# Sparsemax cross-attention with residual, layer norm and a cosine-sine magnitude layer

A Trainium2 kernel in raw Bass, and a series of changes to it. Each change is traced through the code, then its result is given.

Each engine runs a first pass, a `Fori` loop of middle passes and a last pass; a pass computes scores and values for one batch and queries and keys for the next, while the attention output, layer norm and feed-forward part of the batch before are finished. PE writes the two slots of `work` in a fixed order and ACT empties them, counted by `work_full`, while DVE finds the sparsemax thresholds, checks row sums and refines the heads that have a failing row. The buffer `att` is written by ACT with the attention output, overwritten by DVE in `tail2` with the final result, and then read by SP's `store`. Ordering between engines comes from semaphores with absolute counts, and within one engine from program order plus waits.

## The inputs

The reference program's inputs, by name, type and shape:

~~~text
x: float32 [8, 100, 512]
ctx_1024: float32 [8, 722, 512]
L0_xattn_Wq: float32 [512, 512]
L0_xattn_bq: float32 [512]
L0_xattn_Wk: float32 [512, 512]
L0_xattn_bk: float32 [512]
L0_xattn_Wv: float32 [512, 512]
L0_xattn_bv: float32 [512]
L0_xattn_Wo: float32 [512, 512]
L0_xattn_bo: float32 [512]
L0_ffn_theta: float32 [512, 512]
L0_ffn_phi: float32 [512, 512]
L0_ffn_theta_noise: float32 [512, 512]
L0_ffn_phi_noise: float32 [512, 512]
~~~

## The kernel

This version passes the check below.

~~~python
from contextlib import ExitStack
import concourse.bass as bass
from concourse import mybir
F32 = mybir.dt.float32
BF16 = mybir.dt.bfloat16
I32 = mybir.dt.int32
ALU = mybir.AluOpType
ACT = mybir.ActivationFunctionType
AX = mybir.AxisListType.X
P = 128
TWO_PI = 6.283185307179586
TWO_PI_HI = 6.28125
TWO_PI_LO = TWO_PI - TWO_PI_HI
ROUND = 1.5 * 2.0 ** 23
PI_BELOW = 3.1415925
LN_EPS = 1e-5
SUM_TOL = 1e-5
TOP = 40
PIECES = 12
NEWTON_MAX = 28
LOWEST = -3.0e38
class Ring:
    def __init__(self, per_pass):
        self.n, self.per_pass, self.passes = 0, per_pass, 0
    def take(self):
        n = self.n
        self.n += 1
        return n % 2, n, n + self.passes * self.per_pass if self.per_pass else n
def build_kernel(nc, x, ctx_in, Wq, bq, Wk, bk, Wv, bv, Wo, bo, theta, phi, theta_noise, phi_noise, out):
    B, L, D = x.shape
    N = ctx_in.shape[1]
    H = 16
    DH = D // H
    DC = D // P
    G = H // DC
    NC = -(-N // P)
    LAST = N - (NC - 1) * P
    HALF = N // 2
    TH = NC // 2 * L
    SCALE = float(DH) ** -0.5
    NCAND = 8 * PIECES
    cuts = [N * i // PIECES for i in range(PIECES + 1)]
    USES = H + 1 + NC // 2 + 1 + 1 + NC // 2 + 1 + DC
    assert D == DC * P and H == DC * G and N == 2 * HALF and NC % 2 == 0 and USES % 2 == 0
    es = ExitStack()
    with es:
        def sb(name, shape, dt=F32):
            return es.enter_context(nc.sbuf_tensor(name, shape, dt))
        def sem(name):
            return es.enter_context(nc.semaphore(name))
        wq, wk, wv, wo = (sb(n, [P, DC, D]) for n in ("wq", "wk", "wv", "wo"))
        wcos, wsin = sb("wcos", [P, DC, D]), sb("wsin", [P, DC, D])
        ctx_nat = sb("ctx_nat", [P, NC, D])
        ctxT = sb("ctxT", [P, DC, NC * P])
        kT = sb("kT", [P, DC, N])
        v = sb("v", [P, NC, D])
        S = sb("S", [P, H, NC * P])
        pT = sb("pT", [P, G, NC * L])
        qz = sb("qz", [P, DC, G, L])
        q_raw = sb("q_raw", [P, DC, L])
        aT = sb("aT", [P, DC, L])
        xT, x2T = sb("xT", [P, DC, L]), sb("x2T", [P, DC, L])
        ident = sb("ident", [P, P])
        ones = sb("ones", [P, 1])
        bk_c, bq_c, bv_c = sb("bk_c", [P, DC]), sb("bq_c", [P, DC]), sb("bv_c", [P, DC])
        bo_b = sb("bo_b", [L, D])
        xq, xr, xn, x1, x2n, att = (sb(n, [L, D]) for n in ("xq", "xr", "xn", "x1", "x2n", "att"))
        sq = sb("sq", [L, 2, D])
        cand = sb("cand", [L, G, NCAND])
        top = sb("top", [L, G, TOP])
        topz, csum, gk = (sb(n, [L, G, TOP]) for n in ("topz", "csum", "gk"))
        chain0, inv_k = sb("chain0", [L, G, TOP]), sb("inv_k", [L, G, TOP])
        g_max = sb("g_max", [L, G])
        neg_tau = sb("neg_tau", [L, H])
        row_sum = sb("row_sum", [L, H])
        flag = sb("flag", [L, G])
        flag_i = sb("flag_i", [1, G], I32)
        again = sb("again", [P, 32])
        againT = sb("againT", [P, 32])
        again_m = sb("again_m", [P, 1])
        again_i = sb("again_i", [P, 1], I32)
        count, inv_count, total, delta = (sb(n, [L, 1]) for n in ("count", "inv_count", "total", "delta"))
        eps_t = sb("eps_t", [L, 1])
        eps_c = eps_t[:, :]
        scratch = sb("scratch", [L, N], BF16)
        st1, mv1, sd1 = sb("st1", [L, 6]), sb("mv1", [L, 2]), sb("sd1", [L, 2])
        st2, mv2, sd2 = sb("st2", [L, 6]), sb("mv2", [L, 2]), sb("sd2", [L, 2])
        work = es.enter_context(nc.psum_tensor("work", [P, 2, 2, 512], F32))
        tps = es.enter_context(nc.psum_tensor("tps", [P, 2, 512], F32))
        mix_bank = es.enter_context(nc.psum_tensor("mix_bank", [P, 512], F32))
        flag_bank = es.enter_context(nc.psum_tensor("flag_bank", [P, 512], F32))
        mix_ps, flag_ps = mix_bank[:, 0:L], flag_bank[0:1, 0:G]
        in_ctx, in_xq, in_xr = sem("in_ctx"), sem("in_xq"), sem("in_xr")
        in_wk, in_wq, in_wv, in_wo = sem("in_wk"), sem("in_wq"), sem("in_wv"), sem("in_wo")
        in_bias, in_angle = sem("in_bias"), sem("in_angle")
        stored, store_seen = sem("stored"), sem("store_seen")
        pad_zero, ident0, const_ready, bq_scaled = (sem("pad_zero"), sem("ident0"), sem("const_ready"), sem("bq_scaled"))
        dve_const, angle_step = sem("dve_const"), sem("angle_step")
        angle_ready, ffn_w = sem("angle_ready"), sem("ffn_w")
        work_full = sem("work_full")
        xT_ready, q_raw_ready, qz_ready = (sem(n) for n in ("xT_ready", "q_raw_ready", "qz_ready"))
        ctxT_ready, k_ready, v_ready = sem("ctxT_ready"), sem("k_ready"), sem("v_ready")
        s_ready, tau_ready, relu_done = sem("s_ready"), sem("tau_ready"), sem("relu_done")
        flag_ready, flag_sum, verified = sem("flag_ready"), sem("flag_sum"), sem("verified")
        pT_full, pT_ready, mix_full, mix_read = (sem(n) for n in ("pT_full", "pT_ready", "mix_full", "mix_read"))
        att_ready, x1_ready, res_ready = (sem(n) for n in ("att_ready", "x1_ready", "res_ready"))
        find, tau_step, check_step, fix = sem("find"), sem("tau_step"), sem("check_step"), sem("fix")
        scores_seen = sem("scores_seen")
        ln1_stat, ln1_sd, ln1_step, xn_ready = (sem(n) for n in ("ln1_stat", "ln1_sd", "ln1_step", "xn_ready"))
        ln2_stat, ln2_sd, ln2_step, x2n_ready = (sem(n) for n in ("ln2_stat", "ln2_sd", "ln2_step", "x2n_ready"))
        x2T_ready, sq_ready, sqsum_ready, root_ready, y_ready = (
            sem(n) for n in ("x2T_ready", "sq_ready", "sqsum_ready", "root_ready", "y_ready"))
        block = es.enter_context(nc.Block())
        def passes(eng, one_pass, ring=None):
            one_pass(0, True, False)
            if ring:
                ring.passes = 0
                start = ring.n
            with eng.Fori(1, B - 1) as b:
                if ring:
                    ring.passes = b - 1
                one_pass(b, False, False)
            if ring:
                ring.passes = 0
                assert ring.n - start == ring.per_pass
                ring.n = start + (B - 2) * ring.per_pass
            one_pass(B - 1, False, True)
        @block.sync
        def _(sp):
            def load_ctx(b):
                sp.wait_ge(ctxT_ready, NC // 2 * b)
                src = ctx_in[bass.ds(b, 1), :, :]
                sp.dma_start(ctx_nat[:, 0:NC - 1, :],
                             src[:, 0:(NC - 1) * P, :].rearrange("a (c p) d -> p (a c) d", p=P)).then_inc(in_ctx, 16)
                sp.dma_start(ctx_nat[0:LAST, NC - 1, :],
                             src[:, (NC - 1) * P:N, :].rearrange("a p d -> p (a d)")).then_inc(in_ctx, 16)
            def load_x(buf, b, done):
                sp.dma_start(buf[:, :], x[bass.ds(b, 1), :, :].rearrange("a l d -> l (a d)")).then_inc(done, 16)
            def weight(dst, src, done):
                sp.dma_start(dst, src.rearrange("(c p) n -> p c n", p=P)).then_inc(done, 16)
            load_x(xq, 0, in_xq)
            sp.wait_ge(pad_zero, 1)
            load_ctx(0)
            for dst, src in ((bq_c, bq), (bk_c, bk), (bv_c, bv)):
                sp.dma_start(dst[:, :], src.rearrange("(m p) -> p m", p=P),
                             allow_slow_non_contiguous=True).then_inc(in_bias, 16)
            sp.dma_start(bo_b[:, :], bo.rearrange("(a n) -> a n", a=1).broadcast_to([L, D])).then_inc(in_bias, 16)
            weight(wq[:, :, :], Wq, in_wq)
            weight(wk[:, :, :], Wk, in_wk)
            weight(wcos[:, :, :], theta, in_angle)
            weight(v[:, 0:DC, :], theta_noise, in_angle)
            weight(wsin[:, :, :], phi, in_angle)
            weight(wo[:, :, :], Wo, in_wo)
            weight(wv[:, :, :], Wv, in_wv)
            sp.wait_ge(angle_step, 1)
            weight(v[:, 0:DC, :], phi_noise, in_angle)
            def one_pass(b, first, last):
                if not last:
                    sp.wait_ge(xn_ready, b + 1)
                    load_x(xq, b + 1, in_xq)
                if first:
                    load_x(xr, 0, in_xr)
                else:
                    sp.wait_ge(x1_ready, b)
                    load_x(xr, b, in_xr)
                if not last:
                    load_ctx(b + 1)
                if not first:
                    store(b - 1)
                    sp.wait_ge(stored, 16 * b)
                    sp.sem_inc(store_seen, 1)
            def store(b):
                sp.wait_ge(y_ready, b + 1)
                sp.dma_start(out[bass.ds(b, 1), :, :].rearrange("a l d -> l (a d)"), att[:, :]).then_inc(stored, 16)
            passes(sp, one_pass)
            store(B - 1)
            sp.wait_ge(stored, 16 * B)
        @block.gpsimd
        def _(pool):
            pool.memset(ctx_nat[64:P, NC - 1, :], 0.0).then_inc(pad_zero, 1)
            pool.wait_ge(pad_zero, 1)
            pool.memset(S[:, :, N:NC * P], 0.0).then_inc(pad_zero, 1)
            pool.wait_ge(pad_zero, 2)
            pool.memset(ident[:, :], 0.0).then_inc(ident0, 1)
            pool.wait_ge(ident0, 1)
            pool.affine_select(out=ident[:, :], in_=ident[:, :], compare_op=ALU.not_equal, fill=1.0,
                               base=0, pattern=[[-1, P]], channel_multiplier=1).then_inc(const_ready, 1)
            pool.wait_ge(const_ready, 1)
            pool.memset(ones[:, :], 1.0).then_inc(const_ready, 1)
            pool.wait_ge(const_ready, 2)
            pool.memset(qz[:, :, :, :], 0.0).then_inc(const_ready, 1)
            pool.wait_ge(const_ready, 3)
            pool.wait_ge(in_bias, 64)
            pool.tensor_scalar(bq_c[:, :], bq_c[:, :], SCALE, None, ALU.mult).then_inc(bq_scaled, 1)
            pool.wait_ge(bq_scaled, 1)
            def pad_q(b):
                pool.wait_ge(q_raw_ready, b + 1)
                for j in range(G):
                    r = slice(DH * j, DH * (j + 1))
                    pool.tensor_tensor(qz[r, :, j, :], q_raw[r, :, :],
                                       bq_c[r, :].rearrange("p (m a) -> p m a", a=1).broadcast_to([DH, DC, L]),
                                       ALU.add).then_inc(qz_ready, 1)
                    pool.wait_ge(qz_ready, G * b + j + 1)
            def residual(b):
                pool.wait_ge(in_xr, 16 * (b + 1))
                pool.tensor_tensor(xr[:, :], xr[:, :], bo_b[:, :], ALU.add).then_inc(res_ready, 1)
                pool.wait_ge(res_ready, b + 1)
            pad_q(0)
            def one_pass(b, first, last):
                if not first:
                    pass
                if not last:
                    residual(b)
                    pad_q(b + 1)
                else:
                    residual(b)
            passes(pool, one_pass)
        @block.tensor
        def _(pe):
            ring = Ring(USES)
            def take():
                return work[:, ring.take()[0], :, :]
            def transpose_x(src, psum):
                for c in range(DC):
                    last = nc.tensor.transpose(psum[:, c * L:(c + 1) * L], src[:, c * P:(c + 1) * P], ident[0:L, 0:L])
                return last
            def project(psum, lhs, w):
                for c in range(DC):
                    last = nc.tensor.matmul(psum, lhs(c), w(c), start=(c == 0), stop=(c == DC - 1))
                return last
            def q_of(b):
                pe.wait_ge(xT_ready, b + 1)
                pe.wait_ge(v_ready, NC // 2 * b)
                buf = take()
                for m in range(DC):
                    last = project(buf[:, 0, m * L:(m + 1) * L],
                                   lambda c: wq[:, c, m * P:(m + 1) * P], lambda c: xT[:, c, :])
                last.then_inc(work_full, 1)
            def transpose_ctx(b, x2T_before):
                pe.wait_ge(in_ctx, 32 * (b + 1))
                for i in range(NC // 2):
                    if i == 0:
                        pe.wait_ge(x2T_ready, x2T_before)
                    elif i == 1:
                        pe.wait_ge(q_raw_ready, b + 1)
                    else:
                        pe.wait_ge(ctxT_ready, NC // 2 * b + i - 1)
                    buf = take()
                    for j in range(2):
                        for c in range(DC):
                            last = nc.tensor.transpose(buf[:, j, c * P:(c + 1) * P],
                                                       ctx_nat[:, 2 * i + j, c * P:(c + 1) * P], ident[:, :])
                    last.then_inc(work_full, 1)
            def k_of(b, m, squares_before):
                if m == 0:
                    pe.wait_ge(ctxT_ready, NC // 2 * (b + 1))
                elif m == 1:
                    pe.wait_ge(sq_ready, squares_before)
                else:
                    pe.wait_ge(k_ready, DC * b + m - 1)
                buf = take()
                for half in range(2):
                    last = project(buf[:, half, 0:HALF], lambda c: wk[:, c, m * P:(m + 1) * P],
                                   lambda c: ctxT[:, c, half * HALF:(half + 1) * HALF])
                last.then_inc(work_full, 1)
            def v_of(b, i, first, last_pass):
                if i == 0:
                    pe.wait_ge(s_ready, H * (b + 1))
                elif i == 1:
                    if not first:
                        pe.wait_ge(att_ready, b)
                    if not last_pass:
                        pe.wait_ge(xT_ready, b + 2)
                else:
                    pe.wait_ge(v_ready, NC // 2 * b + i - 1)
                buf = take()
                for j in range(2):
                    kc = 2 * i + j
                    last = project(buf[:, j, :], lambda c: ctxT[:, c, kc * P:(kc + 1) * P], lambda c: wv[:, c, :])
                last.then_inc(work_full, 1)
            def scores(b, h):
                if h == 0:
                    pe.wait_ge(k_ready, DC * (b + 1))
                elif h >= 2:
                    pe.wait_ge(s_ready, H * b + h - 1)
                buf = take()
                for half in range(2):
                    last = nc.tensor.matmul(buf[0:L, half, 0:HALF], qz[:, h // G, h % G, :],
                                            kT[:, h // G, half * HALF:(half + 1) * HALF], start=True, stop=True)
                last.then_inc(work_full, 1)
            def transpose_p(b, g):
                pe.wait_ge(verified, DC * b + g + 1)
                for i in range(2 * G):
                    h, half = G * g + i // 2, i % 2
                    if i >= 2:
                        pe.wait_ge(pT_ready, 2 * H * b + 2 * G * g + i - 1)
                    for c in range(NC // 2):
                        kc = half * NC // 2 + c
                        last = nc.tensor.transpose(tps[:, half, c * L:(c + 1) * L],
                                                   S[0:L, h, kc * P:(kc + 1) * P], ident[0:L, 0:L])
                    last.then_inc(pT_full, 1)
            def mix(b, g):
                pe.wait_ge(pT_ready, 2 * (H * b + G * (g + 1)))
                if g == 0:
                    pe.wait_ge(v_ready, NC // 2 * (b + 1))
                else:
                    pe.wait_ge(mix_read, DC * b + g)
                for kc in range(NC):
                    for j in range(G):
                        h = G * g + j
                        last = nc.tensor.matmul(mix_ps[DH * j:DH * (j + 1), :], v[:, kc, DH * h:DH * (h + 1)],
                                                pT[:, j, kc * L:(kc + 1) * L],
                                                start=(kc == 0), stop=(kc == NC - 1))
                last.then_inc(mix_full, 1)
            def sum_flags(b, g):
                pe.wait_ge(flag_ready, DC * b + g + 1)
                nc.tensor.matmul(flag_ps, ones[0:L, :], flag[:, :], start=True, stop=True).then_inc(flag_sum, 1)
            def o_of(b, buf):
                pe.wait_ge(mix_read, DC * (b + 1))
                return project(buf[0:L, 0, :], lambda c: aT[:, c, :], lambda c: wo[:, c, :])
            def xT_of(b, buf):
                pe.wait_ge(xn_ready, b + 1)
                return transpose_x(xn, buf[:, 1, :])
            def x2T_of(b, sem_before, value):
                pe.wait_ge(sem_before, value)
                pe.wait_ge(x2n_ready, b + 1)
                transpose_x(x2n, take()[:, 0, :]).then_inc(work_full, 1)
            def ffn_of(b, sem_before, value):
                pe.wait_ge(sem_before, value)
                pe.wait_ge(x2T_ready, b + 1)
                buf = take()
                project(buf[0:L, 0, :], lambda c: x2T[:, c, :], lambda c: wcos[:, c, :])
                project(buf[0:L, 1, :], lambda c: x2T[:, c, :], lambda c: wsin[:, c, :]).then_inc(work_full, 1)
            pe.wait_ge(const_ready, 3)
            xT_of(0, take()).then_inc(work_full, 1)
            pe.wait_ge(in_wq, 16)
            q_of(0)
            transpose_ctx(0, 0)
            pe.wait_ge(in_wk, 16)
            for m in range(DC):
                k_of(0, m, 0)
            pe.wait_ge(in_wo, 16)
            pe.wait_ge(in_wv, 16)
            def one_pass(b, first, last):
                pe.wait_ge(qz_ready, G * (b + 1))
                for g in range(DC):
                    if not first:
                        transpose_p(b - 1, g)
                        if g == 0:
                            sum_flags(b - 1, DC - 1)
                        mix(b - 1, g)
                    for j in range(G):
                        scores(b, G * g + j)
                pe.wait_ge(s_ready, H * (b + 1) - 1)
                buf = take()
                if not first:
                    end = o_of(b - 1, buf)
                if not last:
                    end = xT_of(b + 1, buf)
                end.then_inc(work_full, 1)
                for i in range(NC // 2):
                    v_of(b, i, first, last)
                sum_flags(b, 0)
                if not first:
                    x2T_of(b - 1, v_ready, NC // 2 * b + 2)
                if not last:
                    q_of(b + 1)
                sum_flags(b, 1)
                if not last:
                    transpose_ctx(b + 1, 0 if first else b)
                if not first:
                    pe.wait_ge(ffn_w, 2)
                    if last:
                        ffn_of(b - 1, v_ready, NC // 2 * (b + 1))
                    else:
                        ffn_of(b - 1, ctxT_ready, NC // 2 * (b + 1) + 2)
                if not last:
                    k_of(b + 1, 0, 0)
                    k_of(b + 1, 1, 0 if first else b)
                sum_flags(b, 2)
                if not last:
                    k_of(b + 1, 2, 0)
                    k_of(b + 1, 3, 0)
            passes(pe, one_pass, ring)
            b = B - 1
            for g in range(DC):
                transpose_p(b, g)
                if g == 0:
                    sum_flags(b, DC - 1)
                mix(b, g)
            pe.wait_ge(x2T_ready, b)
            o_of(b, take()).then_inc(work_full, 1)
            x2T_of(b, sq_ready, b)
            ffn_of(b, att_ready, b + 1)
        @block.scalar
        def _(act):
            ring = Ring(USES)
            def empty():
                slot, n, count_now = ring.take()
                act.wait_ge(work_full, count_now + 1)
                return work[:, slot, :, :]
            def copy(dst, src, **kw):
                return nc.scalar.activation(dst, src, ACT.Copy, **kw)
            def q_of(b):
                copy(q_raw[:, :, :], empty()[:, 0, 0:DC * L].rearrange("p (m l) -> p m l", m=DC),
                     scale=SCALE).then_inc(q_raw_ready, 1)
            def ctxT_of(b, i):
                dst = ctxT[:, :, 2 * i * P:2 * (i + 1) * P].rearrange("p c (j k) -> p j c k", j=2)
                src = empty()
                for j in range(2):
                    last = copy(dst[:, j, :, :], src[:, j, :].rearrange("p (c k) -> p c k", c=DC))
                last.then_inc(ctxT_ready, 1)
            def k_of(b, m):
                nc.scalar.activation(kT[:, m, :].rearrange("p (a n) -> p a n", a=2), empty()[:, :, 0:HALF],
                                     ACT.Identity, bias=bk_c[:, m:m + 1]).then_inc(k_ready, 1)
            def v_of(b, i):
                copy(v[:, 2 * i:2 * i + 2, :], empty()[:, :, :]).then_inc(v_ready, 1)
            def s_of(b, h):
                copy(S[0:L, h, 0:N].rearrange("p (a n) -> p a n", a=2),
                     empty()[0:L, :, 0:HALF]).then_inc(s_ready, 1)
            def relu(b, h):
                if h % G == 0:
                    act.wait_ge(tau_ready, DC * b + h // G + 1)
                nc.scalar.activation(S[0:L, h, 0:N], S[0:L, h, 0:N], ACT.Relu, bias=neg_tau[:, h:h + 1],
                                     accum_out=row_sum[:, h:h + 1]).then_inc(relu_done, 1)
            def pT_of(b, g):
                if g > 0:
                    act.wait_ge(mix_full, DC * b + g)
                for i in range(2 * G):
                    act.wait_ge(pT_full, 2 * H * b + 2 * G * g + i + 1)
                    copy(pT[:, i // 2, i % 2 * TH:(i % 2 + 1) * TH], tps[:, i % 2, 0:TH]).then_inc(pT_ready, 1)
            def mix_of(b, g):
                act.wait_ge(mix_full, DC * b + g + 1)
                nc.scalar.activation(aT[:, g, :], mix_ps, ACT.Identity, bias=bv_c[:, g:g + 1]).then_inc(mix_read, 1)
            def ln_sd(b, mv, sd, stat, done):
                act.wait_ge(stat, b + 1)
                nc.scalar.activation(sd[:, 0:1], mv[:, 1:2], ACT.Sqrt, bias=eps_c).then_inc(done, 1)
            def squares(b):
                nc.scalar.activation(sq[:, :, :], empty()[0:L, :, :], ACT.Square).then_inc(sq_ready, 1)
            def root(b):
                act.wait_ge(sqsum_ready, b + 1)
                nc.scalar.activation(sq[:, 0, :], sq[:, 1, :], ACT.Sqrt).then_inc(root_ready, 1)
            def x2T_of(b):
                copy(x2T[:, :, :], empty()[:, 0, 0:DC * L].rearrange("p (m l) -> p m l", m=DC))\
                    .then_inc(x2T_ready, 1)
            def sines(i, buf):
                act.wait_ge(angle_ready, i + 1)
                nc.scalar.activation(buf[:, :, :], buf[:, :, :], ACT.Sin).then_inc(ffn_w, 1)
            act.wait_ge(dve_const, 3)
            ln_sd(0, mv1, sd1, ln1_stat, ln1_sd)
            copy(xT[:, :, :], empty()[:, 1, 0:DC * L].rearrange("p (m l) -> p m l", m=DC))\
                .then_inc(xT_ready, 1)
            q_of(0)
            for i in range(NC // 2):
                ctxT_of(0, i)
            act.wait_ge(in_bias, 64)
            for m in range(DC):
                k_of(0, m)
            def one_pass(b, first, last):
                for g in range(DC):
                    if not first:
                        pT_of(b - 1, g)
                        mix_of(b - 1, g)
                    for j in range(G):
                        s_of(b, G * g + j)
                        if g == DC - 1:
                            relu(b, j)
                    if g == 1 and not last:
                        ln_sd(b + 1, mv1, sd1, ln1_stat, ln1_sd)
                src = empty()
                if not first:
                    if last:
                        act.wait_ge(stored, 16 * (b - 1))
                    copy(att[:, :], src[0:L, 0, :]).then_inc(att_ready, 1)
                if not last:
                    copy(xT[:, :, :], src[:, 1, 0:DC * L].rearrange("p (m l) -> p m l", m=DC)).then_inc(xT_ready, 1)
                relu(b, G)
                if first:
                    act.wait_ge(angle_step, 9)
                v_of(b, 0)
                relu(b, G + 1)
                v_of(b, 1)
                if first:
                    sines(0, wcos)
                    sines(1, wsin)
                else:
                    ln_sd(b - 1, mv2, sd2, ln2_stat, ln2_sd)
                relu(b, G + 2)
                v_of(b, 2)
                relu(b, G + 3)
                if not first:
                    x2T_of(b - 1)
                relu(b, 2 * G)
                if not last:
                    q_of(b + 1)
                relu(b, 2 * G + 1)
                if not last:
                    ctxT_of(b + 1, 0)
                relu(b, 2 * G + 2)
                if not last:
                    ctxT_of(b + 1, 1)
                relu(b, 2 * G + 3)
                if not last:
                    ctxT_of(b + 1, 2)
                if not first:
                    squares(b - 1)
                for m in range(DC):
                    if not last:
                        k_of(b + 1, m)
                    relu(b, 3 * G + m)
                    if m == 1 and not first:
                        root(b - 1)
            passes(act, one_pass, ring)
            b = B - 1
            for g in range(DC):
                pT_of(b, g)
                mix_of(b, g)
            act.wait_ge(stored, 16 * (B - 1))
            copy(att[:, :], empty()[0:L, 0, :]).then_inc(att_ready, 1)
            ln_sd(b, mv2, sd2, ln2_stat, ln2_sd)
            x2T_of(b)
            squares(b)
            root(b)
        @block.vector
        def _(dve):
            FIND = G + G * (2 * TOP // 8 - 1)
            def layer_norm(b, src, in_wait, stats, mv, sd, dst, stat, sd_done, step, done):
                dve.sem_clear(step)
                in_wait()
                nc.vector.bn_stats(stats[:, :], src[:, :]).then_inc(step, 1)
                dve.wait_ge(step, 1)
                nc.vector.bn_aggr(mv[:, :], stats[:, :]).then_inc(stat, 1)
                dve.wait_ge(sd_done, b + 1)
                nc.vector.reciprocal(sd[:, 1:2], sd[:, 0:1]).then_inc(step, 1)
                dve.wait_ge(step, 2)
                nc.vector.tensor_scalar(dst[:, :], src[:, :], mv[:, 0:1], sd[:, 1:2],
                                        ALU.subtract, ALU.mult).then_inc(done, 1)
            def ln1(b):
                layer_norm(b, xq, lambda: dve.wait_ge(in_xq, 16 * (b + 1)), st1, mv1, sd1, xn,
                           ln1_stat, ln1_sd, ln1_step, xn_ready)
            def thresholds(b, g):
                base = step = 0
                dve.wait_ge(s_ready, H * b + G * (g + 1))
                dve.sem_inc(scores_seen, 1)
                dve.sem_clear(find)
                dve.sem_clear(tau_step)
                for j in range(G):
                    h = G * g + j
                    for i in range(PIECES):
                        last = nc.vector.max(cand[:, j, 8 * i:8 * i + 8], S[0:L, h, cuts[i]:cuts[i + 1]])
                    last.then_inc(find, 1)
                n = G
                for r in range(TOP // 8):
                    for j in range(G):
                        dve.wait_ge(find, base + n - G + j + 1)
                        nc.vector.max(top[:, j, 8 * r:8 * r + 8], cand[:, j, :]).then_inc(find, 1)
                    n += G
                    if r < TOP // 8 - 1:
                        for j in range(G):
                            dve.wait_ge(find, base + n - G + j + 1)
                            nc.vector.match_replace(cand[:, j, :], top[:, j, 8 * r:8 * r + 8], cand[:, j, :],
                                                    LOWEST).then_inc(find, 1)
                        n += G
                assert n == FIND
                dve.wait_ge(find, base + FIND)
                nc.vector.tensor_tensor(topz[:, :, :], top[:, :, :], top[:, :, 0:1].broadcast_to([L, G, TOP]),
                                        ALU.subtract).then_inc(tau_step, 1)
                dve.wait_ge(tau_step, step + 1)
                flat = lambda t: t[:, :, :].rearrange("p g k -> p (g k)")
                nc.vector.tensor_tensor_scan(flat(csum), flat(chain0), flat(topz), 0.0,
                                             ALU.mult, ALU.add).then_inc(tau_step, 1)
                dve.wait_ge(tau_step, step + 2)
                nc.vector.scalar_tensor_tensor(flat(gk), flat(csum), -1.0, flat(inv_k),
                                               ALU.add, ALU.mult).then_inc(tau_step, 1)
                dve.wait_ge(tau_step, step + 3)
                nc.vector.reduce_max(g_max[:, :], gk[:, :, :], AX).then_inc(tau_step, 1)
                dve.wait_ge(tau_step, step + 4)
                nc.vector.scalar_tensor_tensor(neg_tau[:, G * g:G * (g + 1)], g_max[:, :], -1.0, top[:, :, 0],
                                               ALU.mult, ALU.subtract).then_inc(tau_ready, 1)
            def newton(h, n):
                p = S[0:L, h, 0:N]
                nc.vector.tensor_scalar(scratch[:, :], p, 0.0, None, ALU.is_gt, ALU.add,
                                        accum_out=count[:, :]).then_inc(fix, 1)
                dve.wait_ge(fix, n + 1)
                nc.vector.tensor_scalar(scratch[:, :], p, 1.0, None, ALU.mult, ALU.add,
                                        accum_out=total[:, :]).then_inc(fix, 1)
                nc.vector.reciprocal(inv_count[:, :], count[:, :]).then_inc(fix, 1)
                dve.wait_ge(fix, n + 3)
                nc.vector.scalar_tensor_tensor(delta[:, :], total[:, :], -1.0, inv_count[:, :],
                                               ALU.add, ALU.mult).then_inc(fix, 1)
                dve.wait_ge(fix, n + 4)
                nc.vector.tensor_scalar(delta[:, :], delta[:, :], 0.0, None, ALU.max).then_inc(fix, 1)
                dve.wait_ge(fix, n + 5)
                nc.vector.tensor_scalar(p, p, delta[:, :], 0.0, ALU.subtract, ALU.max).then_inc(fix, 1)
                dve.wait_ge(fix, n + 6)
                return n + 6
            def refine(h):
                dve.sem_clear(fix)
                n = newton(h, 0)
                n = newton(h, n)
                nc.vector.tensor_scalar(scratch[:, :], S[0:L, h, 0:N], 1.0, None, ALU.mult, ALU.add,
                                        accum_out=total[:, :]).then_inc(fix, 1)
                dve.wait_ge(fix, n + 1)
                nc.vector.tensor_scalar(again[0:L, 0:1], total[:, :], 1.0 + SUM_TOL, None, ALU.is_gt).then_inc(fix, 1)
                dve.wait_ge(fix, n + 2)
                nc.vector.transpose(againT[:, :], again[:, :]).then_inc(fix, 1)
                dve.wait_ge(fix, n + 3)
                nc.vector.reduce_max(again_m[:, :], againT[:, :], AX).then_inc(fix, 1)
                dve.wait_ge(fix, n + 4)
                nc.vector.tensor_copy(again_i[:, :], again_m[:, :]).then_inc(fix, 1)
                dve.wait_ge(fix, n + 5)
                left = [dve.value_load(again_i[32 * q:32 * q + 1, 0:1], min_val=0, max_val=1) for q in range(P // 32)]
                with dve.If(left[0] + left[1] + left[2] + left[3] > 0):
                    with dve.Fori(0, NEWTON_MAX) as _:
                        dve.sem_clear(fix)
                        newton(h, 0)
            def mark(b, g):
                dve.wait_ge(relu_done, H * b + G * (g + 1))
                nc.vector.tensor_scalar(flag[:, :], row_sum[:, G * g:G * (g + 1)], 1.0 + SUM_TOL, None,
                                        ALU.is_gt).then_inc(flag_ready, 1)
            def settle(b, g):
                dve.sem_clear(check_step)
                dve.wait_ge(flag_sum, DC * b + g + 1)
                nc.vector.tensor_copy(flag_i[:, :], flag_ps).then_inc(check_step, 1)
                dve.wait_ge(check_step, 1)
                for j in range(G):
                    rows_left = dve.value_load(flag_i[0:1, j:j + 1], min_val=0, max_val=L)
                    with dve.If(rows_left > 0):
                        refine(G * g + j)
                dve.sem_inc(verified, 1)
            def check(b, g):
                mark(b, g)
                settle(b, g)
            def tail1(b):
                def x1_of():
                    dve.wait_ge(att_ready, b + 1)
                    dve.wait_ge(res_ready, b + 1)
                    nc.vector.tensor_tensor(x1[:, :], att[:, :], xr[:, :], ALU.add).then_inc(x1_ready, 1)
                    dve.wait_ge(x1_ready, b + 1)
                layer_norm(b, x1, x1_of, st2, mv2, sd2, x2n, ln2_stat, ln2_sd, ln2_step, x2n_ready)
            def tail2(b):
                dve.wait_ge(sq_ready, b + 1)
                nc.vector.tensor_tensor(sq[:, 1, :], sq[:, 0, :], sq[:, 1, :], ALU.add).then_inc(sqsum_ready, 1)
                dve.wait_ge(root_ready, b + 1)
                nc.vector.tensor_tensor(att[:, :], x1[:, :], sq[:, 0, :], ALU.add).then_inc(y_ready, 1)
            def angles(i, w, shift):
                n = [4 * i]
                turns = pT[:, :, :].rearrange("p g n -> p (g n)")[:, 0:DC * D].rearrange("p (c n) -> p c n", c=DC)
                def link(ins):
                    ins.then_inc(angle_step, 1)
                    n[0] += 1
                    dve.wait_ge(angle_step, n[0])
                n[0] = 8 * i
                link(nc.vector.tensor_tensor(w[:, :, :], w[:, :, :], v[:, 0:DC, :], ALU.add))
                link(nc.vector.tensor_scalar(turns, w[:, :, :], shift, 1.0 / TWO_PI, ALU.add, ALU.mult))
                link(nc.vector.tensor_scalar(turns, turns, ROUND, None, ALU.add))
                link(nc.vector.tensor_scalar(turns, turns, ROUND, None, ALU.subtract))
                link(nc.vector.scalar_tensor_tensor(w[:, :, :], turns, -TWO_PI_HI, w[:, :, :], ALU.mult, ALU.add))
                link(nc.vector.scalar_tensor_tensor(w[:, :, :], turns, -TWO_PI_LO, w[:, :, :], ALU.mult, ALU.add))
                link(nc.vector.tensor_scalar(w[:, :, :], w[:, :, :], shift, PI_BELOW, ALU.add, ALU.min))
                link(nc.vector.tensor_scalar(w[:, :, :], w[:, :, :], -PI_BELOW, None, ALU.max))
                dve.sem_inc(angle_ready, 1)
            nc.vector.memset(chain0[:, :, 1:TOP], 1.0)
            nc.vector.memset(chain0[:, :, 0:1], 0.0)
            nc.vector.memset(again[:, :], 0.0)
            for k in range(TOP):
                last = nc.vector.memset(inv_k[:, :, k:k + 1], 1.0 / (k + 1))
            last.then_inc(dve_const, 1)
            nc.vector.memset(eps_c, LN_EPS).then_inc(dve_const, 2)
            dve.wait_ge(dve_const, 3)
            ln1(0)
            dve.wait_ge(in_angle, 48)
            angles(0, wcos, TWO_PI / 4)
            dve.wait_ge(in_angle, 64)
            angles(1, wsin, 0.0)
            def one_pass(b, first, last):
                if not first:
                    check(b - 1, DC - 1)
                thresholds(b, 0)
                if not last:
                    ln1(b + 1)
                thresholds(b, 1)
                check(b, 0)
                thresholds(b, 2)
                if not first:
                    tail1(b - 1)
                check(b, 1)
                thresholds(b, 3)
                check(b, 2)
                if not first:
                    tail2(b - 1)
            passes(dve, one_pass)
            check(B - 1, DC - 1)
            tail1(B - 1)
            tail2(B - 1)
_INS = ["x", "ctx_1024", "L0_xattn_Wq", "L0_xattn_bq", "L0_xattn_Wk", "L0_xattn_bk", "L0_xattn_Wv", "L0_xattn_bv",
        "L0_xattn_Wo", "L0_xattn_bo", "L0_ffn_theta", "L0_ffn_phi", "L0_ffn_theta_noise", "L0_ffn_phi_noise"]
def kernel(**inputs):
    import numpy as np
    import concourse.bacc as bacc
    from concourse.bass_utils import run_bass_kernel_spmd
    nc = bacc.Bacc("TRN2", target_bir_lowering=False, num_devices=1)
    arrays, args = {}, []
    for name in _INS:
        a = np.ascontiguousarray(inputs[name])
        arrays[f"in_{name}"] = a
        args.append(nc.dram_tensor(f"in_{name}", a.shape, mybir.dt.from_np(a.dtype), kind="ExternalInput").ap())
    args.append(nc.dram_tensor("out_y", inputs["x"].shape, F32, kind="ExternalOutput").ap())
    build_kernel(nc, *args)
    r = run_bass_kernel_spmd(nc, [arrays], core_ids=[0])
    return r.results[0]["out_y"]
~~~

## The check

Each version is built for the chip and then run in the instruction-level simulator with its race detector on. The run must end, and the outputs must be finite and agree with the reference within bounds. A version can fail by a data race (a PSUM bank conflict among them), a semaphore race, a deadlock, NaN or inf, wrong values, a read of memory that it has not written, or a refusal by the build. The simulator fills memory that was never written with NaN and refuses most reads of bytes that still belong to an earlier tile.

## Change 1, to the kernel above

~~~diff
--- before.py
+++ after.py
@@ -93,7 +93,7 @@
         in_ctx, in_xq, in_xr = sem("in_ctx"), sem("in_xq"), sem("in_xr")
         in_wk, in_wq, in_wv, in_wo = sem("in_wk"), sem("in_wq"), sem("in_wv"), sem("in_wo")
         in_bias, in_angle = sem("in_bias"), sem("in_angle")
-        stored, store_seen = sem("stored"), sem("store_seen")
+        stored = sem("stored")
         pad_zero, ident0, const_ready, bq_scaled = (sem("pad_zero"), sem("ident0"), sem("const_ready"), sem("bq_scaled"))
         dve_const, angle_step = sem("dve_const"), sem("angle_step")
         angle_ready, ffn_w = sem("angle_ready"), sem("ffn_w")
@@ -167,8 +167,6 @@
                     load_ctx(b + 1)
                 if not first:
                     store(b - 1)
-                    sp.wait_ge(stored, 16 * b)
-                    sp.sem_inc(store_seen, 1)
             def store(b):
                 sp.wait_ge(y_ready, b + 1)
                 sp.dma_start(out[bass.ds(b, 1), :, :].rearrange("a l d -> l (a d)"), att[:, :]).then_inc(stored, 16)
@@ -301,10 +299,9 @@
                     last.then_inc(pT_full, 1)
             def mix(b, g):
                 pe.wait_ge(pT_ready, 2 * (H * b + G * (g + 1)))
+                pe.wait_ge(mix_read, DC * b + g)
                 if g == 0:
                     pe.wait_ge(v_ready, NC // 2 * (b + 1))
-                else:
-                    pe.wait_ge(mix_read, DC * b + g)
                 for kc in range(NC):
                     for j in range(G):
                         h = G * g + j
@@ -424,8 +421,7 @@
                 nc.scalar.activation(S[0:L, h, 0:N], S[0:L, h, 0:N], ACT.Relu, bias=neg_tau[:, h:h + 1],
                                      accum_out=row_sum[:, h:h + 1]).then_inc(relu_done, 1)
             def pT_of(b, g):
-                if g > 0:
-                    act.wait_ge(mix_full, DC * b + g)
+                act.wait_ge(mix_full, DC * b + g)
                 for i in range(2 * G):
                     act.wait_ge(pT_full, 2 * H * b + 2 * G * g + i + 1)
                     copy(pT[:, i // 2, i % 2 * TH:(i % 2 + 1) * TH], tps[:, i % 2, 0:TH]).then_inc(pT_ready, 1)
~~~

The change drops `store_seen` and SP's per-pass wait on `stored`, and makes `mix` wait on `mix_read` and `pT_of` on `mix_full` for every `g`. Two things are to be checked: whether each middle-pass copy into `att` comes after the previous `store` has finished reading `att`, and whether the `g == 0` waits in `mix` and `pT_of` ask only for counts already certain to come.

In a middle pass `b`, ACT's `copy(att[:, :], src[0:L, 0, :])` overwrites what `store(b - 2)` reads. SP issued that store at the end of pass `b - 1`, and its next DMA is `load_x(xq, b + 1, in_xq)`. Both have `L` as slowest dimension, so both use the same lowest-numbered engines. The Trainium skill's page "DMA: Bandwidth & Descriptors" states that when a later descriptor of one queue completes, an earlier one has finished reading. The load's full count leads through `ln1(b + 1)`, `xn_ready` at `b + 2` and `xT_of(b + 1, buf)` to the `work_full` count that `empty()` awaits. The copy therefore follows the read. The last pass has no such load, and there `act.wait_ge(stored, 16 * (b - 1))` stands.

At `g == 0`, `mix` asks for `mix_read` at `DC * b`. `o_of(b - 1, buf)` already waited for that count one pass earlier. `pT_of` asks for `mix_full` at `DC * b`, which ACT's own `mix_of(b - 1, DC - 1)` already awaited. For batch 0 both ask for 0, so neither wait adds a dependency.

Verdict: it passes the check.

Result: the version passed the check.

## Change 2, on top of change 1

~~~diff
--- before.py
+++ after.py
@@ -465,8 +465,7 @@
                         ln_sd(b + 1, mv1, sd1, ln1_stat, ln1_sd)
                 src = empty()
                 if not first:
-                    if last:
-                        act.wait_ge(stored, 16 * (b - 1))
+                    act.wait_ge(stored, 16 * (b - 1))
                     copy(att[:, :], src[0:L, 0, :]).then_inc(att_ready, 1)
                 if not last:
                     copy(xT[:, :, :], src[:, 1, 0:DC * L].rearrange("p (m l) -> p m l", m=DC)).then_inc(xT_ready, 1)
@@ -511,7 +510,6 @@
             for g in range(DC):
                 pT_of(b, g)
                 mix_of(b, g)
-            act.wait_ge(stored, 16 * (B - 1))
             copy(att[:, :], empty()[0:L, 0, :]).then_inc(att_ready, 1)
             ln_sd(b, mv2, sd2, ln2_stat, ln2_sd)
             x2T_of(b)
~~~

The change makes ACT wait on `stored` before the `att` copy in every pass but the first, and removes the wait before the `att` copy after the passes. Two things are to be checked: whether the final copy into `att` is ordered after `store(B - 2)` has read it, and whether `16 * (b - 1)` in each pass covers the store that last read `att`.

After the passes, ACT's `copy(att[:, :], empty()[0:L, 0, :])` overwrites the buffer that `store(B - 2)` reads. SP issues that store at the end of the last pass, and its next DMA is `store(B - 1)`, which needs this very copy for `y_ready` at `B`. The copy itself waits on `work_full`, and PE's `o_of(b, take())` behind it waits on `x2T_ready` and `mix_read`; nothing in that chain looks at `stored`. DVE's `check(B - 1, DC - 1)` comes after `tail2(B - 2)`, so the copy does follow the `y_ready` increment. That increment only starts the store. ACT's last wait on `stored`, in pass `B - 1`, asks for `16 * (B - 2)`, which ends with `store(B - 3)`. The read by `store(B - 2)` is left unordered.

Inside a pass, the copy replaces what `store(b - 2)` read. Stores 0 to `b - 2` add 16 each, `16 * (b - 1)` in all, and `store(b - 1)` cannot add before this copy, so that wait is exact. The final write to `att` still races with the DMA's read.

Verdict: it fails with a data race.

Result: the version failed with a data race.

~~~text
RaceCondition: Single-core race (core 0)
WRITE(att) without proper synchronization with prior op READ(att) that updates stored to 112, but this WRITE only waited on stored >= 96. The prior op is SDMA packets on HWDGE queue of SP (qSPDynamicHW) engines 0,1,2,3,4,5,6,7,8,9 (#50 on engine 0).
Prior Instruction I-121 :  SP DMACopy wait:S[y_ready]>=7 out=[dt.float32@out_y_set+307200:[[512, 100], [1, 512]]] in=[dt.float32@att_set:[[512, 100], [1, 512]]] queue=qSPDynamicHW mode=Copy oob_is_err=True cce_op=AluOpType.bypass single_packet=False ant_dge_precooked=True  update:S[stored]+=16
Current Instruction I-2295 : ACT Activation wait:S[work_full]>=240 out=[dt.float32@att_set:[[512, 100], [1, 512]]] in=[dt.float32@work_set+1024:[[2048, 100], [1, 512]], 0, 1, 0] func=ActivationFunctionType.Copy  update:S[att_ready]++1
~~~

## Change 3, on top of change 1

~~~diff
--- before.py
+++ after.py
@@ -299,9 +299,10 @@
                     last.then_inc(pT_full, 1)
             def mix(b, g):
                 pe.wait_ge(pT_ready, 2 * (H * b + G * (g + 1)))
-                pe.wait_ge(mix_read, DC * b + g)
                 if g == 0:
                     pe.wait_ge(v_ready, NC // 2 * (b + 1))
+                else:
+                    pe.wait_ge(mix_read, DC * b + g)
                 for kc in range(NC):
                     for j in range(G):
                         h = G * g + j
@@ -465,8 +466,7 @@
                         ln_sd(b + 1, mv1, sd1, ln1_stat, ln1_sd)
                 src = empty()
                 if not first:
-                    if last:
-                        act.wait_ge(stored, 16 * (b - 1))
+                    act.wait_ge(stored, 16 * (b - 1))
                     copy(att[:, :], src[0:L, 0, :]).then_inc(att_ready, 1)
                 if not last:
                     copy(xT[:, :, :], src[:, 1, 0:DC * L].rearrange("p (m l) -> p m l", m=DC)).then_inc(xT_ready, 1)
~~~

The change limits `mix`'s wait on `mix_read` to `g > 0` again, and makes ACT wait on `stored` before the `att` copy in every pass but the first. Two things are to be checked: whether `mix(b, 0)` writes `mix_ps` only after `mix_of(b - 1, DC - 1)` has read it, and whether `stored` can reach `16 * (b - 1)` before ACT's copy without SP needing that copy.

`mix_ps` is read by ACT's `mix_of`, which adds one to `mix_read` for each group. The last read for batch `b - 1`, `mix_of(b - 1, DC - 1)`, brings the count to `DC * b`. PE reaches `mix(b, 0)` in pass `b + 1`, or after the passes for the last batch. In pass `b`, earlier in PE's program, `o_of(b - 1, buf)` holds PE at `pe.wait_ge(mix_read, DC * (b + 1))` with its own argument `b - 1`, which is the same `DC * b`. Every read of the old `mix_ps` is thus complete before `mix(b, 0)` writes. Batch 0 has no earlier reader.

ACT's new wait in pass `b` needs stores 0 to `b - 2`. SP issues `store(b - 2)` in pass `b - 1`, once `y_ready` is `b - 1`. That count comes from `tail2(b - 2)` in DVE's pass `b - 1`, fed by `root(b - 2)` in ACT's pass `b - 1`. All of these precede the copy in pass `b`, and none needs it. `store(b - 1)` does need it, so it cannot fill the count early.

Verdict: it passes the check.

Result: the version passed the check.

## Change 4, on top of change 1

~~~diff
--- before.py
+++ after.py
@@ -465,8 +465,6 @@
                         ln_sd(b + 1, mv1, sd1, ln1_stat, ln1_sd)
                 src = empty()
                 if not first:
-                    if last:
-                        act.wait_ge(stored, 16 * (b - 1))
                     copy(att[:, :], src[0:L, 0, :]).then_inc(att_ready, 1)
                 if not last:
                     copy(xT[:, :, :], src[:, 1, 0:DC * L].rearrange("p (m l) -> p m l", m=DC)).then_inc(xT_ready, 1)
~~~

The change removes ACT's wait on `stored` before the `att` copy in the last pass, and keeps the one before the copy after the passes. Two things are to be checked: whether the last pass's copy into `att` is ordered after `store(B - 3)` has read it, and whether the remaining wait for `16 * (B - 1)` orders the final copy after `store(B - 2)`.

In the last pass `b` is `B - 1`, and the copy overwrites the buffer that `store(B - 3)` reads, which is SP's last DMA of pass `B - 2`. In a middle pass, `load_x(xq, b + 1, in_xq)` follows the store on the same queue and engines, and its completion reaches ACT through `ln1`, `xn_ready` and `xT_of`. In the last pass `if not last:` leaves out the load, `ln1` and `xT_of`. SP's next DMA is then `load_x(xr, b, in_xr)`, behind `sp.wait_ge(x1_ready, b)`. `x1_ready` at `B - 1` comes from `tail1(B - 2)`, which waits for `att_ready` at `B - 1`, raised by this copy. `empty()` awaits the `work_full` count of `o_of(B - 2)`, which stands behind waits on `s_ready` and `mix_read`. The copy follows the `y_ready` increment that starts `store(B - 3)`, but nothing orders it after the read.

The remaining `act.wait_ge(stored, 16 * (B - 1))` counts stores 0 to `B - 2`, and `store(B - 1)` cannot add before the final copy, so that copy is ordered. The last pass's write to `att` races with the DMA's read.

Verdict: it fails with a data race.

Result: the version failed with a data race.

~~~text
RaceCondition: Single-core race (core 0)
WRITE(att) without proper synchronization with prior op READ(att) that updates stored to 96, but this WRITE only waited on stored >= 0. The prior op is SDMA packets on HWDGE queue of SP (qSPDynamicHW) engines 0,1,2,3,4,5,6,7,8,9 (#48 on engine 0).
Prior Instruction I-115 :  SP DMACopy out=[dt.float32@out_y_set:R[SP_tmp_113][[512, 100], [1, 512]], R64[SP_bcreg1_lo:SP_bcreg1_hi]] in=[dt.float32@att_set:[[512, 100], [1, 512]], R64[SP_bcreg1_lo:SP_bcreg1_hi]] queue=qSPDynamicHW mode=Copy oob_is_err=True cce_op=AluOpType.bypass single_packet=False ant_dge_precooked=True  update:S[stored]+=16
[cut]
~~~
